# A change to a kernel

A Trainium2 kernel in Tile for eight cores. Each change is traced through the code before it is run; then its result is given, and at the end why.

## The inputs

From the reference program:

~~~python
kernel_name = 'mk_metaformer_d1_conv_nchw256_r4_a75ec5'
_drawn_inputs = setup_float32
def setup_float32(seed: int=0):
    np.random.seed(seed)
    _w = jnp.asarray
    def _rec_inputs():
        import jax
        import jax.numpy as jnp
        _gk = jax.random.key(0)
        x = 7.22e-05 + 1 * jax.random.normal(jax.random.fold_in(_gk, 1), (8, 64, 16, 16), jnp.float32)
        return x
    x = _rec_inputs()
    def _L0_conv_setup():
        import jax, jax.numpy as jnp
        import numpy as np
        key = jax.random.key(0)
        ks = jax.random.split(key, 7)
        B, C, H, W = (8, 64, 16, 16)
        Ck, Cv, Co = (32, 32, 64)
        s = lambda fan_in: 1.0 / np.sqrt(fan_in)
        return {'x': jax.random.normal(ks[0], (B, C, H, W), dtype=jnp.float32), 'w_kq': jax.random.normal(ks[1], (Ck, C), dtype=jnp.float32) * s(C), 'b_kq': jax.random.normal(ks[2], (Ck,), dtype=jnp.float32) * s(C), 'w_v': jax.random.normal(ks[3], (Cv, C), dtype=jnp.float32) * s(C), 'b_v': jax.random.normal(ks[4], (Cv,), dtype=jnp.float32) * s(C), 'w_o': jax.random.normal(ks[5], (Co, Cv), dtype=jnp.float32) * s(Cv), 'b_o': jax.random.normal(ks[6], (Co,), dtype=jnp.float32) * s(Cv)}
    _L0_conv_all = _L0_conv_setup()
    _L0_conv_in = {k: v for k, v in _L0_conv_all.items() if k in ('w_kq', 'b_kq', 'w_v', 'b_v', 'w_o', 'b_o')}
    del _L0_conv_all
    def _L0_ffn_setup():
        import jax, jax.numpy as jnp
        import numpy as np
        N_EXPERTS = 8
        TOP_K = 2
        key = jax.random.key(0)
        ks = jax.random.split(key, 5)
        B, T, C, E, H = (8, 512, 64, 8, 682)
        scale = 1.0 / np.sqrt(C)
        return {'x': jax.random.normal(ks[0], (B, T, C), dtype=jnp.float32), 'router_w': jax.random.normal(ks[1], (E, C), dtype=jnp.float32) * scale, 'w1': jax.random.normal(ks[2], (E, H, C), dtype=jnp.float32) * scale, 'w2': jax.random.normal(ks[3], (E, C, H), dtype=jnp.float32) * (1.0 / np.sqrt(H)), 'w3': jax.random.normal(ks[4], (E, H, C), dtype=jnp.float32) * scale}
    _L0_ffn_all = _L0_ffn_setup()
    _L0_ffn_in = {k: v for k, v in _L0_ffn_all.items() if k in ('router_w', 'w1', 'w2', 'w3')}
    del _L0_ffn_all
    return {'x': x, 'L0_conv_w_kq': _L0_conv_in['w_kq'], 'L0_conv_b_kq': _L0_conv_in['b_kq'], 'L0_conv_w_v': _L0_conv_in['w_v'], 'L0_conv_b_v': _L0_conv_in['b_v'], 'L0_conv_w_o': _L0_conv_in['w_o'], 'L0_conv_b_o': _L0_conv_in['b_o'], 'L0_ffn_router_w': _L0_ffn_in['router_w'], 'L0_ffn_w1': _L0_ffn_in['w1'], 'L0_ffn_w2': _L0_ffn_in['w2'], 'L0_ffn_w3': _L0_ffn_in['w3']}
def setup_float32(seed=0):
    import zlib
    import numpy as np
    out = dict(_drawn_inputs(seed))
    spreads = {}
    factors = {'L0_conv_b_kq': 4.796}
    for name, (base, spread) in spreads.items():
        noise = np.random.default_rng([zlib.crc32(name.encode()), seed]).standard_normal(out[name].shape)
        drawn = base * np.exp(spread * noise) if base else spread * noise
        out[name] = jnp.asarray(drawn.astype(out[name].dtype))
    for name, factor in factors.items():
        out[name] = (out[name] * factor).astype(out[name].dtype)
    return out
def setup_inputs():
    return {k: jnp.asarray(v).astype(jnp.bfloat16) for k, v in setup_float32(0).items()}
~~~

## The kernel

This version passes the check below.

~~~python
from concourse import mybir
F32 = mybir.dt.float32
BF = mybir.dt.bfloat16
ACT = mybir.ActivationFunctionType
OP = mybir.AluOpType
AX = mybir.AxisListType
ENG = mybir.EngineType
NE = 8
NM = 5
MAIN = 640
REM = 42
BASE0 = 0
CORES = ("core_a", "core_b", "hbm")
def input_shard_spec():
    return {
        "x": (CORES, None, None, None),
        "L0_ffn_w1": (CORES, None, None),
        "L0_ffn_w2": (CORES, None, None),
        "L0_ffn_w3": (CORES, None, None),
    }
def kernel(tc, ins, outs):
    nc = tc.nc
    ins = {k: v[tuple(slice(None) for _ in v.shape)] for k, v in ins.items()}
    out = outs[0][:, :, :, :]
    with tc.sbuf_pool(name="sb", bufs=1) as sb:
        wall = [
            sb.tile([128, NE, 384], BF, name="w13a"),
            sb.tile([128, NE, 320], BF, name="w13b"),
            sb.tile([128, NE, 384], BF, name="w2all"),
        ]
        every = sb.tile([64, NE, 256], BF, name="every")
        with tc.collective(
            replica_groups=[list(range(8))], shared_outs=[w[:] for w in wall] + [every[:]], sems=4
        ) as cc:
            with tc.manual_schedule(engines={ENG.PE, ENG.Activation, ENG.DVE, ENG.SP, ENG.Pool}):
                _body(tc, nc, sb, ins, out, cc, wall, every)
CAP = 128
def _body(tc, nc, sb, ins, out, cc, wall, every):
    x = ins["x"].rearrange("b c h w -> (b c) (h w)")
    w1, w3, w2 = (ins["L0_ffn_" + k].rearrange("e r c -> (e r) c") for k in ("w1", "w3", "w2"))
    def bcast(k, dst, src):
        inc = cc.remote_dma_broadcast_einops(dst[:], src, remote_sem=cc.sems[k], repeat="R p f -> S p R f")
        cc.wait_inc(cc.sems[k], inc, acquire=[dst[:]])
    def T(shape, dtype, name):
        return sb.tile(shape, dtype, name=name)
    xs = T([64, 256], BF, "xs")
    wkq = T([32, 64], BF, "wkq")
    wv = T([32, 64], BF, "wv")
    wo = T([64, 32], BF, "wo")
    bkq = T([32, 1], BF, "bkq")
    bv = T([32, 1], BF, "bv")
    bo = T([1, 64], BF, "bo")
    rw = T([8, 64], BF, "rw")
    w13n = [T([128, NM * 64], BF, f"wn{s}") for s in range(2)]
    w13r = [T([64, 64], BF, f"wr{s}") for s in range(2)]
    n2 = T([64, 704], BF, "n2")
    ones2 = T([128, 256], BF, "ones2")
    nc.vector.memset(ones2[:], 1.0)
    for s in range(2):
        nc.vector.memset(w13r[s][:], 0.0)
    nc.vector.memset(n2[:, 682:704], 0.0)
    nc.sync.dma_start(out=xs[:], in_=x)
    nc.scalar.dma_start(out=wkq[:], in_=ins["L0_conv_w_kq"])
    for s, w in enumerate((w1, w3)):
        nc.sync.dma_start(out=w13n[s][:], in_=w[0:MAIN].rearrange("(p m) c -> p (m c)", p=128))
    for s, w in enumerate((w1, w3)):
        nc.sync.dma_start(out=w13r[s][0:REM, :], in_=w[MAIN:682])
    nc.sync.dma_start(out=n2[:, 0:682], in_=w2)
    nc.sync.dma_start(out=rw[:], in_=ins["L0_ffn_router_w"])
    nc.sync.dma_start(out=bo[:], in_=ins["L0_conv_b_o"].unsqueeze(0))
    ident = T([128, 128], BF, "ident")
    nc.gpsimd.affine_select(
        out=ident[:], in_=ones2[:, 0:128], pattern=[[-1, 128]], compare_op=OP.is_equal, fill=0.0, base=0, channel_multiplier=1
    )
    nc.gpsimd.dma_start(out=bkq[:], in_=ins["L0_conv_b_kq"].unsqueeze(1))
    nc.gpsimd.dma_start(out=wo[:], in_=ins["L0_conv_w_o"])
    nc.gpsimd.dma_start(out=wv[:], in_=ins["L0_conv_w_v"])
    nc.gpsimd.dma_start(out=bv[:], in_=ins["L0_conv_b_v"].unsqueeze(1))
    tri = T([128, 128], BF, "tri")
    nc.gpsimd.affine_select(
        out=tri[:], in_=ones2[:, 0:128], pattern=[[1, 128]], compare_op=OP.is_ge, fill=0.0, base=0, channel_multiplier=-1
    )
    slot = T([128, 2 * CAP], BF, "slot")
    nc.gpsimd.iota(slot[:], pattern=[[1, 2 * CAP]], base=1, channel_multiplier=0, allow_small_or_imprecise_dtypes=True)
    w2r = T([128, NE, 64], BF, "w2r")
    nc.gpsimd.memset(w2r[:], 0.0)
    nc.scalar.preload_act_table_set("natural_log_exp_and_others")
    mean64 = T([64, 32], BF, "mean64")
    nc.vector.memset(mean64[:], 1.0 / 64)
    eps6 = T([128, 1], F32, "eps6")
    nc.vector.memset(eps6[:], 1e-6)
    eps5 = T([128, 1], F32, "eps5")
    nc.vector.memset(eps5[:], 1e-5)
    ones = T([1, 128], BF, "ones")
    nc.vector.memset(ones[:], 1.0)
    cen = T([64, 128], BF, "cen")
    for h in range(2):
        nc.vector.tensor_scalar(cen[:, 64 * h : 64 * h + 64], ident[0:64, 0:64], -1.0 / 64, None, op0=OP.add)
    wloc = [T([128, 384], BF, "l0"), T([128, 320], BF, "l1"), T([128, 384], BF, "l2")]
    with tc.psum_pool(name="ps1", bufs=1) as ps1:
        def pa(shape, dtype=F32):
            return ps1.tile(shape, dtype, name="pa", tag="a", bufs=7)
        p_warm = ps1.tile([128, 256], F32, name="p_warm", tag="w", bufs=1)
        def warm(n):
            for _ in range(n):
                nc.tensor.matmul(p_warm[:], lhsT=ident[:], rhs=ones2[:])
        p_xc = pa([64, 256])
        nc.tensor.matmul(p_xc[:], lhsT=cen[:, 0:64], rhs=xs[:])
        p_xc2 = pa([64, 256])
        nc.tensor.matmul(p_xc2[:], lhsT=cen[:, 0:64], rhs=xs[:])
        sq = T([64, 256], BF, "sq")
        nc.scalar.activation(sq[:], p_xc[:], ACT.Square)
        xc = T([64, 256], BF, "xc")
        nc.vector.tensor_copy(xc[:], p_xc2[:])
        p_w = pa([64, 32], BF)
        nc.tensor.transpose(p_w[:, 0:32], wkq[:], ident[0:32, 0:32])
        wkqT = T([64, 32], BF, "wkqT")
        nc.vector.tensor_copy(wkqT[:], p_w[:, 0:32])
        p_var = pa([32, 256])
        nc.tensor.matmul(p_var[:], lhsT=mean64[:], rhs=sq[:])
        p_kq = pa([32, 256])
        nc.tensor.matmul(p_kq[:], lhsT=wkqT[:], rhs=xc[:])
        p_vT = pa([128, 2])
        for i in range(2):
            nc.tensor.matmul(p_vT[:, i : i + 1], lhsT=sq[:, 128 * i : 128 * i + 128], rhs=mean64[:, 0:1])
        lr = T([32, 256], F32, "lr")
        nc.scalar.activation(lr[:], p_var[:], ACT.Ln, bias=eps6[0:32, :])
        r = T([32, 256], F32, "r")
        nc.scalar.activation(r[:], lr[:], ACT.Exp, scale=-0.5)
        lrT = T([128, 2], F32, "lrT")
        nc.scalar.activation(lrT[:], p_vT[:], ACT.Ln, bias=eps6[:])
        rT = T([128, 2], F32, "rT")
        nc.scalar.activation(rT[:], lrT[:], ACT.Exp, scale=-0.5)
        bkq32 = T([32, 1], F32, "bkq32")
        nc.vector.tensor_copy(bkq32[:], bkq[:])
        p_w13 = pa([128, 704], BF)
        for s in range(2):
            o = slice(64 * s, 64 * s + 64)
            for m in range(NM):
                nc.tensor.transpose(p_w13[o, 128 * m : 128 * m + 128], w13n[s][:, 64 * m : 64 * m + 64], ident[:])
        nc.scalar.copy(wloc[0][:], p_w13[:, 0:384])
        bcast(0, wall[0], wloc[0][:])
        p_sm = pa([128, 256], BF)
        nc.tensor.transpose(p_sm[0:32, 0:64], wo[:], ident[0:64, 0:64])
        for i in range(2):
            nc.tensor.transpose(p_sm[:, 128 + 64 * i : 192 + 64 * i], xs[:, 128 * i : 128 * i + 128], ident[0:64, 0:64])
        woT = T([32, 64], BF, "woT")
        nc.scalar.copy(woT[:], p_sm[0:32, 0:64])
        t0 = T([32, 256], BF, "t0")
        nc.vector.tensor_tensor(t0[:], p_kq[:], r[:], op=OP.mult)
        tb = T([32, 256], BF, "tb")
        nc.vector.tensor_scalar(tb[:], t0[:], bkq32[:], None, op0=OP.add)
        p_s = [pa([128, 256]) for _ in range(2)]
        for i in range(2):
            nc.tensor.matmul(p_s[i][:], lhsT=tb[:, 128 * i : 128 * i + 128], rhs=t0[:])
        p_v = pa([128, 136])
        nc.tensor.matmul(p_v[0:64, 0:64], lhsT=wv[:], rhs=woT[:])
        wvoT = T([64, 64], BF, "wvoT")
        nc.scalar.copy(wvoT[:], p_v[0:64, 0:64])
        nc.tensor.transpose(p_sm[0:64, 64:72], rw[:], ident[0:8, 0:8])
        bvb = T([32, 128], BF, "bvb")
        nc.vector.tensor_copy(bvb[:], bv[:].to_broadcast([32, 128]))
        nmx = T([128, 2], F32, "nmx")
        for i in range(2):
            nc.vector.tensor_reduce(nmx[:, i : i + 1], p_s[i][:], axis=AX.X, op=OP.max, negate=True)
        zz = T([128, 2], F32, "zz")
        rz = T([128, 2], F32, "rz")
        et = T([128, 2, 256], BF, "et")
        eT = T([128, 2, 256], BF, "eT")
        for i in range(2):
            nc.scalar.activation(
                et[:, i, :], p_s[i][:], ACT.Exp, bias=nmx[:, i : i + 1], accum_out=zz[:, i : i + 1]
            )
        rw0 = T([64, 8], BF, "rw0")
        nc.vector.tensor_copy(rw0[:], p_sm[0:64, 64:72])
        for s in range(2):
            o = slice(64 * s, 64 * s + 64)
            nc.tensor.transpose(p_w13[o, 640:704], w13r[s][:], ident[0:64, 0:64])
        nc.scalar.copy(wloc[1][:], p_w13[:, 384:704])
        bcast(1, wall[1], wloc[1][:])
        p_vv = pa([128, 2, 64])
        for i in range(2):
            nc.tensor.matmul(p_vv[:, i, :], lhsT=xc[:, 128 * i : 128 * i + 128], rhs=wvoT[:])
        nc.tensor.matmul(p_v[:, 64:128], lhsT=bvb[:], rhs=woT[:], start=True, stop=False)
        nc.tensor.matmul(p_v[:, 64:128], lhsT=ones[:], rhs=bo[:], start=False, stop=True)
        nc.tensor.matmul(p_v[:, 128:136], lhsT=cen[:], rhs=rw0[:])
        vT = T([128, 2, 64], BF, "vT")
        for i in range(2):
            nc.vector.tensor_scalar(vT[:, i, :], p_vv[:, i, :], rT[:, i : i + 1], None, op0=OP.mult)
        t32 = T([128, 2, 64], F32, "t32")
        p_eT = []
        for i in range(2):
            p = pa([128, 2, 128], BF)
            p_eT.append(p)
            for j in range(2):
                nc.tensor.transpose(p[:, j, :], et[:, i, 128 * j : 128 * j + 128], ident[:])
            nc.vector.tensor_copy(eT[:, i, :], p[:].rearrange("p a b -> p (a b)"))
            nc.vector.reciprocal(rz[:, i : i + 1], zz[:, i : i + 1])
        rwT = T([128, 2, 8], BF, "rwT")
        nc.vector.tensor_copy(rwT[:, 0, :], p_v[:, 128:136])
        bb = T([128, 64], F32, "bb")
        nc.vector.tensor_copy(bb[:], p_v[:, 64:128])
        xTb = T([128, 2, 64], F32, "xTb")
        nc.vector.tensor_tensor(
            xTb[:],
            p_sm[:, 128:256].rearrange("p (a c) -> p a c", a=2),
            bb[:].unsqueeze(1).to_broadcast([128, 2, 64]),
            op=OP.add,
        )
        nc.vector.tensor_tensor(rwT[:, 1, :], p_v[:, 128:136], rwT[:, 0, :], op=OP.subtract)
        p_o = []
        for i in range(2):
            p = pa([128, 64])
            p_o.append(p)
            for j in range(2):
                nc.tensor.matmul(
                    p[:], lhsT=eT[:, i, 128 * j : 128 * j + 128], rhs=vT[:, j, :], start=(j == 0), stop=(j == 1)
                )
        for i in range(2):
            nc.vector.scalar_tensor_tensor(
                t32[:, i, :], p_o[i][:], rz[:, i : i + 1], xTb[:, i, :], op0=OP.mult, op1=OP.add
            )
        p_w2 = pa([128, 384], BF)
        for m in range(NM):
            nc.tensor.transpose(p_w2[:, 64 * m : 64 * m + 64], n2[:, m:MAIN:NM], ident[0:64, 0:64])
        for h in range(2):
            nc.tensor.transpose(p_w2[64 * h : 64 * h + 64, 320:384], n2[:, MAIN:704], ident[0:64, 0:64])
        warm(2)
        td = T([128, 2, 2, 64], BF, "td")
        nc.scalar.copy(td[:, :, 0, :], t32[:])
        st = T([128, 2, 6], F32, "st")
        mv = T([128, 2, 2], F32, "mv")
        for i in range(2):
            nc.vector.bn_stats(st[:, i, :], t32[:, i, :])
        nc.vector.tensor_tensor(td[:, :, 1, :], t32[:], td[:, :, 0, :], op=OP.subtract)
        for i in range(2):
            nc.vector.bn_aggr(mv[:, i, :], st[:, i, :])
        p_t = pa([128, 2, 128], BF)
        for i in range(2):
            nc.tensor.transpose(p_t[:, i, :], td[:, i, :, :], ident[:])
        warm(2)
        lr2 = T([128, 2], F32, "lr2")
        nc.scalar.activation(lr2[:], mv[:, :, 1], ACT.Ln, bias=eps5[:])
        rs = T([128, 2], F32, "rs")
        nc.scalar.activation(rs[:], lr2[:], ACT.Exp, scale=-0.5)
        nc.scalar.copy(wloc[2][:], p_w2[:])
        bcast(2, wall[2], wloc[2][:])
        nc.scalar.preload_act_table_set("silu_and_others")
        hlT = T([128, 256], BF, "hlT")
        nc.vector.tensor_copy(hlT[:], p_t[:].rearrange("p a b -> p (a b)"))
        p_l = pa([128, 2, 8])
        for i in range(2):
            for j in range(2):
                nc.tensor.matmul(
                    p_l[:, i, :], lhsT=hlT[:, 128 * i : 128 * i + 128], rhs=rwT[:, j, :], start=(j == 0), stop=(j == 1)
                )
        warm(4)
        tn = T([128, 2, 2, 64], BF, "tn")
        for i in range(2):
            nc.vector.tensor_scalar(
                tn[:, i],
                t32[:, i, :].unsqueeze(1).to_broadcast([128, 2, 64]),
                mv[:, i, 0:1],
                rs[:, i : i + 1],
                op0=OP.subtract,
                op1=OP.mult,
            )
        top = T([128, 2, 8], F32, "top")
        for i in range(2):
            nc.vector.max(top[:, i, :], p_l[:, i, :])
        msk = T([128, 2, 8], BF, "msk")
        nc.vector.tensor_tensor(msk[:], p_l[:], top[:, :, 1:2].to_broadcast([128, 2, 8]), op=OP.is_ge)
        p_c = pa([128, 2, 8])
        nc.tensor.matmul(p_c[:, 0, :], lhsT=tri[:], rhs=msk[:, 0, :])
        nc.tensor.matmul(p_c[:, 1, :], lhsT=tri[:], rhs=msk[:, 1, :], start=True, stop=False)
        nc.tensor.matmul(p_c[:, 1, :], lhsT=ones2[:, 0:128], rhs=msk[:, 0, :], start=False, stop=True)
        p_n = pa([1, 8])
        for i in range(2):
            nc.tensor.matmul(p_n[:], lhsT=ones2[:, 0:1], rhs=msk[:, i, :], start=(i == 0), stop=(i == 1))
        warm(4)
        d = T([128, 2, 8], F32, "d")
        for i in range(2):
            nc.vector.tensor_scalar(
                d[:, i, :], p_l[:, i, :], top[:, i, 0:1], rs[:, i : i + 1], op0=OP.subtract, op1=OP.mult
            )
        th = T([128, 2, 8], F32, "th")
        nc.scalar.activation(th[:], d[:], ACT.Tanh, scale=0.5)
        rank = T([128, 2, 8], F32, "rank")
        nc.vector.tensor_tensor(rank[:], p_c[:], msk[:], op=OP.mult)
        cnt = T([1, 1], mybir.dt.int32, "cnt")
        nc.vector.tensor_reduce(cnt[:], p_n[:], axis=AX.X, op=OP.max)
        P = T([128, 2, NE, CAP], BF, "P")
        def onehot(eng, e, base):
            for i in range(2):
                eng.tensor_scalar(
                    P[:, i, e, :], slot[:, base : base + CAP], rank[:, i, e : e + 1], None, op0=OP.is_equal
                )
        for e in range(6):
            onehot(nc.vector, e, BASE0)
        for e in range(6, 8):
            onehot(nc.gpsimd, e, BASE0)
        den = T([128, 2, 8], F32, "den")
        nc.vector.tensor_scalar(den[:], th[:], -1.0, 1.0, op0=OP.mult, op1=OP.add)
        nc.vector.reciprocal(den[:], den[:])
        ee = T([128, 2, 2, 8], F32, "ee")
        nc.vector.scalar_tensor_tensor(ee[:, 0], th[:], 1.0, den[:], op0=OP.add, op1=OP.mult)
        nc.vector.tensor_tensor(ee[:, 1], ee[:, 0], msk[:], op=OP.mult)
        sums = T([128, 2, 2], F32, "sums")
        nc.vector.tensor_reduce(sums[:], ee[:], axis=AX.X, op=OP.add)
        S = T([128, 2], F32, "S")
        nc.vector.scalar_tensor_tensor(S[:], sums[:, 0], 1e-9, sums[:, 1], op0=OP.mult, op1=OP.add)
        nc.vector.reciprocal(S[:], S[:])
        g = T([128, 2, 8], BF, "g")
        nc.vector.tensor_tensor(g[:], ee[:, 1], S[:].unsqueeze(2).to_broadcast([128, 2, 8]), op=OP.mult)
    for h in range(2):
        o = slice(64 * h, 64 * h + 64)
        nc.gpsimd.tensor_copy(w2r[o, h::2, :], wall[2][o, h::2, 320:384])
    def wcol(e, m):
        return wall[0][:, e, 128 * m : 128 * m + 128] if m < 3 else wall[1][:, e, 128 * (m - 3) : 128 * m - 256]
    units = []
    for q in range(4):
        for e in (2 * q, 2 * q + 1):
            for m in range(NM):
                units.append([(e, wcol(e, m), slice(0, 128), wall[2][:, e, 64 * m : 64 * m + 64], m)])
        units.append(
            [(e, wall[1][:, e, 256:320], slice(64 * (e % 2), 64 * (e % 2) + 64), w2r[:, e, :], NM) for e in (2 * q, 2 * q + 1)]
        )
    NG = 11
    gs = T([128, NE], F32, "gs")
    PT = T([128, NE, 256], BF, "PT")
    X = T([128, NE, CAP], BF, "X")
    hs = T([128, 44, CAP], BF, "hs")
    hm = T([128, 44, CAP], BF, "hm")
    ys = T([128, NE, 64], BF, "ys")
    BUFS = {"h1": 2, "m": 3, "y": 2, "o": 1}
    with tc.psum_pool(name="ps2", bufs=1, reuse_waits="tile") as ps2:
        def gather(q, tag, copy):
            pX = ps2.tile([128, 2, CAP], F32, name="pX", tag=tag, bufs=BUFS[tag])
            for i in range(2):
                nc.tensor.matmul(
                    pX[:], lhsT=tn[:, i], rhs=P[:, i, 2 * q : 2 * q + 2, :], start=(i == 0), stop=(i == 1)
                )
            copy(X[:, 2 * q : 2 * q + 2, :], pX[:])
        def spread(q, copy):
            pT = ps2.tile([128, 2, 2, 128], BF, name="pT", tag="m", bufs=3)
            for e in range(2):
                for i in range(2):
                    nc.tensor.transpose(pT[:, e, i, :], P[:, i, 2 * q + e, :], ident[:])
            copy(PT[:, 2 * q : 2 * q + 2, :], pT[:].rearrange("p a b c -> p a (b c)"))
        def slot_gates():
            pg = ps2.tile([128, NE], F32, name="pg", tag="m", bufs=3)
            for e in range(NE):
                for i in range(2):
                    nc.tensor.matmul(
                        pg[:, e : e + 1], lhsT=P[:, i, e, :], rhs=g[:, i, e : e + 1], start=(i == 0), stop=(i == 1)
                    )
            nc.scalar.copy(gs[:], pg[:])
        def hidden(k):
            p1 = ps2.tile([128, 4, CAP], F32, name="p1", tag="h1", bufs=2)
            p3 = ps2.tile([128, 4, CAP], F32, name="p3", tag="m", bufs=3)
            for a in range(4):
                for e, w, cols, w2s, m in units[4 * k + a]:
                    nc.tensor.matmul(p1[cols, a, :], lhsT=w[0:64], rhs=X[0:64, e, :])
                    nc.tensor.matmul(p3[cols, a, :], lhsT=w[64:128], rhs=X[64:128, e, :])
            u = slice(4 * k, 4 * k + 4)
            nc.scalar.activation(hs[:, u, :], p1[:], ACT.Silu)
            nc.vector.tensor_tensor(hm[:, u, :], p3[:], hs[:, u, :], op=OP.mult)
        pye = {}
        def ymm(k):
            for u in range(4 * k, 4 * k + 4):
                q, j = divmod(u, 11)
                if j == 0:
                    pye[q] = ps2.tile([128, 2, 64], F32, name="p_ye", tag="y", bufs=2)
                for e, w, cols, w2s, m in units[u]:
                    nc.tensor.matmul(
                        pye[q][:, e % 2, :], lhsT=hm[:, u, :], rhs=w2s,
                        start=(j == 0), stop=(m == NM and e % 2 == 1),
                    )
                if j == 10:
                    for e in (2 * q, 2 * q + 1):
                        nc.scalar.mul(ys[:, e, :], pye[q][:, e % 2, :], gs[:, e : e + 1])
        def overflow():
            for e in range(NE):
                onehot(nc.vector, e, CAP - BASE0)
            slot_gates()
            for q in range(4):
                gather(q, "m", nc.vector.tensor_copy)
                spread(q, nc.vector.tensor_copy)
            for k in range(NG):
                hidden(k)
                ymm(k)
            p_f = ps2.tile([128, 2, 64], F32, name="p_f", tag="h1", bufs=2)
            for i in range(2):
                for e in range(NE):
                    nc.tensor.matmul(
                        p_f[:, i, :], lhsT=PT[:, e, 128 * i : 128 * i + 128], rhs=ys[:, e, :],
                        start=(e == 0), stop=(e == NE - 1),
                    )
            nc.vector.tensor_tensor(t32[:], t32[:], p_f[:], op=OP.add)
            nc.vector.tensor_copy(td[:, :, 0, :], t32[:])
            nc.vector.tensor_tensor(td[:, :, 1, :], t32[:], td[:, :, 0, :], op=OP.subtract)
        def combine(q):
            for e in (2 * q, 2 * q + 1):
                nc.tensor.matmul(p_y[0][:], lhsT=ys[:, e, :], rhs=PT[:, e, :], start=False, stop=(e == NE - 1))
        p_y = [None]
        for q, tag in enumerate(("y", "y", "o", "h1")[0:2]):
            gather(q, tag, nc.scalar.copy)
        for k in range(NG):
            hidden(k)
            if k == 0:
                gather(2, "o", nc.scalar.copy)
                gather(3, "y", nc.scalar.copy)
            if k == 1:
                slot_gates()
            if k >= 2:
                ymm(k - 2)
            if k in (2, 4, 6, 8):
                spread(k // 2 - 1, nc.scalar.copy)
            if k == 3:
                p_y[0] = ps2.tile([64, 256], F32, name="p_y", tag="o", bufs=1)
                for j in range(2):
                    for i in range(2):
                        nc.tensor.matmul(
                            p_y[0][:, 128 * i : 128 * i + 128], lhsT=td[:, i, j, :], rhs=ident[:],
                            start=(i == 0 and j == 0), stop=False,
                        )
            if k in (5, 8):
                combine((k - 5) // 3)
        ymm(NG - 2)
        combine(2)
        ymm(NG - 1)
        combine(3)
        p_y = p_y[0]
        yo = T([64, 256], BF, "yo")
        nc.vector.tensor_copy(yo[:], p_y[:])
    bcast(3, every, yo[:])
    o4 = out.rearrange("r c h w -> c r (h w)")
    for i, eng in enumerate((nc.sync, nc.scalar)):
        eng.dma_start(out=o4[32 * i : 32 * i + 32], in_=every[32 * i : 32 * i + 32, :, :])
~~~

## The check

Each version is built for the chip and then run in the instruction-level simulator with its race detector on. The run must end, and the outputs must be finite and agree with the reference within bounds. A version can fail by a data race, a semaphore race, a deadlock, NaN or inf, wrong values, a read of memory that it has not written, or a refusal by the build. The simulator fills memory that was never written with NaN and refuses most reads of bytes that still belong to an earlier tile. Tile gives a tile its slot at its first write; tiles of one tag take their slots in the order in which the code first writes them, while other ready work may be reordered; a deadlock over slots is found when the kernel is built.

## Change 1, to the kernel above

~~~diff
--- before.py
+++ after.py
@@ -289,16 +289,27 @@
         nc.vector.tensor_tensor(rank[:], p_c[:], msk[:], op=OP.mult)
         cnt = T([1, 1], mybir.dt.int32, "cnt")
         nc.vector.tensor_reduce(cnt[:], p_n[:], axis=AX.X, op=OP.max)
-        P = T([128, 2, NE, CAP], BF, "P")
-        def onehot(eng, e, base):
+        class Pass:
+            def __init__(self, name, base, tag):
+                self.base = base
+                self.P = T([128, 2, NE, CAP], BF, name + "P")
+                self.gs = T([128, NE], F32, name + "gs")
+                self.PT = T([128, NE, 256], BF, name + "PT")
+                self.X = T([128, NE, CAP], BF, name + "X")
+                self.hs = T([128, 44, CAP], BF, name + "hs")
+                self.hm = T([128, 44, CAP], BF, name + "hm")
+                self.ys = T([128, NE, 64], BF, name + "ys")
+                self.pye, self.tag = {}, tag
+        one, two = Pass("a", BASE0, "y"), Pass("b", CAP - BASE0, "o")
+        def onehot(z, eng, e):
             for i in range(2):
                 eng.tensor_scalar(
-                    P[:, i, e, :], slot[:, base : base + CAP], rank[:, i, e : e + 1], None, op0=OP.is_equal
+                    z.P[:, i, e, :], slot[:, z.base : z.base + CAP], rank[:, i, e : e + 1], None, op0=OP.is_equal
                 )
         for e in range(6):
-            onehot(nc.vector, e, BASE0)
+            onehot(one, nc.vector, e)
         for e in range(6, 8):
-            onehot(nc.gpsimd, e, BASE0)
+            onehot(one, nc.gpsimd, e)
         den = T([128, 2, 8], F32, "den")
         nc.vector.tensor_scalar(den[:], th[:], -1.0, 1.0, op0=OP.mult, op1=OP.add)
         nc.vector.reciprocal(den[:], den[:])
@@ -326,74 +337,67 @@
             [(e, wall[1][:, e, 256:320], slice(64 * (e % 2), 64 * (e % 2) + 64), w2r[:, e, :], NM) for e in (2 * q, 2 * q + 1)]
         )
     NG = 11
-    gs = T([128, NE], F32, "gs")
-    PT = T([128, NE, 256], BF, "PT")
-    X = T([128, NE, CAP], BF, "X")
-    hs = T([128, 44, CAP], BF, "hs")
-    hm = T([128, 44, CAP], BF, "hm")
-    ys = T([128, NE, 64], BF, "ys")
     BUFS = {"h1": 2, "m": 3, "y": 2, "o": 1}
     with tc.psum_pool(name="ps2", bufs=1, reuse_waits="tile") as ps2:
-        def gather(q, tag, copy):
+        def gather(z, q, tag, copy):
             pX = ps2.tile([128, 2, CAP], F32, name="pX", tag=tag, bufs=BUFS[tag])
             for i in range(2):
                 nc.tensor.matmul(
-                    pX[:], lhsT=tn[:, i], rhs=P[:, i, 2 * q : 2 * q + 2, :], start=(i == 0), stop=(i == 1)
+                    pX[:], lhsT=tn[:, i], rhs=z.P[:, i, 2 * q : 2 * q + 2, :], start=(i == 0), stop=(i == 1)
                 )
-            copy(X[:, 2 * q : 2 * q + 2, :], pX[:])
-        def spread(q, copy):
+            copy(z.X[:, 2 * q : 2 * q + 2, :], pX[:])
+        def spread(z, q, copy):
             pT = ps2.tile([128, 2, 2, 128], BF, name="pT", tag="m", bufs=3)
             for e in range(2):
                 for i in range(2):
-                    nc.tensor.transpose(pT[:, e, i, :], P[:, i, 2 * q + e, :], ident[:])
-            copy(PT[:, 2 * q : 2 * q + 2, :], pT[:].rearrange("p a b c -> p a (b c)"))
-        def slot_gates():
+                    nc.tensor.transpose(pT[:, e, i, :], z.P[:, i, 2 * q + e, :], ident[:])
+            copy(z.PT[:, 2 * q : 2 * q + 2, :], pT[:].rearrange("p a b c -> p a (b c)"))
+        def slot_gates(z):
             pg = ps2.tile([128, NE], F32, name="pg", tag="m", bufs=3)
             for e in range(NE):
                 for i in range(2):
                     nc.tensor.matmul(
-                        pg[:, e : e + 1], lhsT=P[:, i, e, :], rhs=g[:, i, e : e + 1], start=(i == 0), stop=(i == 1)
+                        pg[:, e : e + 1], lhsT=z.P[:, i, e, :], rhs=g[:, i, e : e + 1], start=(i == 0), stop=(i == 1)
                     )
-            nc.scalar.copy(gs[:], pg[:])
-        def hidden(k):
+            nc.scalar.copy(z.gs[:], pg[:])
+        def hidden(z, k):
             p1 = ps2.tile([128, 4, CAP], F32, name="p1", tag="h1", bufs=2)
             p3 = ps2.tile([128, 4, CAP], F32, name="p3", tag="m", bufs=3)
             for a in range(4):
                 for e, w, cols, w2s, m in units[4 * k + a]:
-                    nc.tensor.matmul(p1[cols, a, :], lhsT=w[0:64], rhs=X[0:64, e, :])
-                    nc.tensor.matmul(p3[cols, a, :], lhsT=w[64:128], rhs=X[64:128, e, :])
+                    nc.tensor.matmul(p1[cols, a, :], lhsT=w[0:64], rhs=z.X[0:64, e, :])
+                    nc.tensor.matmul(p3[cols, a, :], lhsT=w[64:128], rhs=z.X[64:128, e, :])
             u = slice(4 * k, 4 * k + 4)
-            nc.scalar.activation(hs[:, u, :], p1[:], ACT.Silu)
-            nc.vector.tensor_tensor(hm[:, u, :], p3[:], hs[:, u, :], op=OP.mult)
-        pye = {}
-        def ymm(k):
+            nc.scalar.activation(z.hs[:, u, :], p1[:], ACT.Silu)
+            nc.vector.tensor_tensor(z.hm[:, u, :], p3[:], z.hs[:, u, :], op=OP.mult)
+        def ymm(z, k):
             for u in range(4 * k, 4 * k + 4):
                 q, j = divmod(u, 11)
                 if j == 0:
-                    pye[q] = ps2.tile([128, 2, 64], F32, name="p_ye", tag="y", bufs=2)
+                    z.pye[q] = ps2.tile([128, 2, 64], F32, name="p_ye", tag=z.tag, bufs=BUFS[z.tag])
                 for e, w, cols, w2s, m in units[u]:
                     nc.tensor.matmul(
-                        pye[q][:, e % 2, :], lhsT=hm[:, u, :], rhs=w2s,
+                        z.pye[q][:, e % 2, :], lhsT=z.hm[:, u, :], rhs=w2s,
                         start=(j == 0), stop=(m == NM and e % 2 == 1),
                     )
                 if j == 10:
                     for e in (2 * q, 2 * q + 1):
-                        nc.scalar.mul(ys[:, e, :], pye[q][:, e % 2, :], gs[:, e : e + 1])
+                        nc.scalar.mul(z.ys[:, e, :], z.pye[q][:, e % 2, :], z.gs[:, e : e + 1])
         def overflow():
             for e in range(NE):
-                onehot(nc.vector, e, CAP - BASE0)
-            slot_gates()
+                onehot(two, nc.vector, e)
+            slot_gates(two)
             for q in range(4):
-                gather(q, "m", nc.vector.tensor_copy)
-                spread(q, nc.vector.tensor_copy)
+                gather(two, q, "m", nc.vector.tensor_copy)
+                spread(two, q, nc.vector.tensor_copy)
             for k in range(NG):
-                hidden(k)
-                ymm(k)
+                hidden(two, k)
+                ymm(two, k)
             p_f = ps2.tile([128, 2, 64], F32, name="p_f", tag="h1", bufs=2)
             for i in range(2):
                 for e in range(NE):
                     nc.tensor.matmul(
-                        p_f[:, i, :], lhsT=PT[:, e, 128 * i : 128 * i + 128], rhs=ys[:, e, :],
+                        p_f[:, i, :], lhsT=two.PT[:, e, 128 * i : 128 * i + 128], rhs=two.ys[:, e, :],
                         start=(e == 0), stop=(e == NE - 1),
                     )
             nc.vector.tensor_tensor(t32[:], t32[:], p_f[:], op=OP.add)
@@ -401,22 +405,28 @@
             nc.vector.tensor_tensor(td[:, :, 1, :], t32[:], td[:, :, 0, :], op=OP.subtract)
         def combine(q):
             for e in (2 * q, 2 * q + 1):
-                nc.tensor.matmul(p_y[0][:], lhsT=ys[:, e, :], rhs=PT[:, e, :], start=False, stop=(e == NE - 1))
+                nc.tensor.matmul(p_y[0][:], lhsT=one.ys[:, e, :], rhs=one.PT[:, e, :], start=False, stop=(e == NE - 1))
         p_y = [None]
         for q, tag in enumerate(("y", "y", "o", "h1")[0:2]):
-            gather(q, tag, nc.scalar.copy)
+            gather(one, q, tag, nc.scalar.copy)
         for k in range(NG):
-            hidden(k)
+            hidden(one, k)
             if k == 0:
-                gather(2, "o", nc.scalar.copy)
-                gather(3, "y", nc.scalar.copy)
+                gather(one, 2, "o", nc.scalar.copy)
+                gather(one, 3, "y", nc.scalar.copy)
             if k == 1:
-                slot_gates()
+                slot_gates(one)
             if k >= 2:
-                ymm(k - 2)
+                ymm(one, k - 2)
             if k in (2, 4, 6, 8):
-                spread(k // 2 - 1, nc.scalar.copy)
+                spread(one, k // 2 - 1, nc.scalar.copy)
             if k == 3:
+                many = nc.values_load(
+                    cnt[0:1, 0:1], engines=[ENG.PE, ENG.Activation, ENG.DVE], min_val=0, max_val=256,
+                    skip_runtime_bounds_check_because="a count of 256 tokens",
+                )
+                with tc.If(many > CAP):
+                    overflow()
                 p_y[0] = ps2.tile([64, 256], F32, name="p_y", tag="o", bufs=1)
                 for j in range(2):
                     for i in range(2):
@@ -426,9 +436,9 @@
                         )
             if k in (5, 8):
                 combine((k - 5) // 3)
-        ymm(NG - 2)
+        ymm(one, NG - 2)
         combine(2)
-        ymm(NG - 1)
+        ymm(one, NG - 1)
         combine(3)
         p_y = p_y[0]
         yo = T([64, 256], BF, "yo")
~~~

### Trace

1. The diff, hunk by hunk.
 - Hunk 1: `class Pass` gives each pass its own P, gs, PT, X, hs, hm, ys, an own `pye` dict and a PSUM tag. `one` has base 0 and tag "y". `two` has base 128 and tag "o". `onehot` takes the pass.
 - Hunk 2: the six old SBUF tiles go. `gather`, `spread`, `slot_gates`, `hidden` and `ymm` take `z`. `p_ye` takes `z.tag` and `BUFS[z.tag]`. `overflow` uses `two`.
 - Hunk 3: `combine` reads `one.ys` and `one.PT`. At k == 3 `values_load` reads `cnt` into PE, Activation and DVE registers, and `tc.If(many > CAP)` wraps `overflow()` ahead of `p_y`.
 - Hunk 4: the tail calls pass `one`.

2. SBUF space. One pass per partition is P 4096, gs 32, PT 4096, X 2048, hs 11264, hm 11264 and ys 1024, or 33824 bytes. Only the second pass is growth. The four shared tiles take 21504, and the rest is a few tens of KiB at most. The total stays far below the roughly 208 KiB that the Trainium skill's SBUF page calls usable.

3. Names. Does any helper still read an old global? `gather` reads `z.P` and `tn`, and writes `z.X`. `spread` reads `z.P` and writes `z.PT`. `slot_gates` reads `z.P` and `g`, and writes `z.gs`. `hidden` reads `z.X`, and writes `z.hs` and `z.hm`. `ymm` reads `z.hm` and `z.gs`, and writes `z.ys`. `p_f` reads `two.PT` and `two.ys`. `combine` reads only `one`. Main calls write `one` and overflow calls write `two`, so no name is left without a writer.

4. First reads inside the branch. `onehot(two, nc.vector, e)` for e = 0..7 and i = 0, 1 fills all of two.P from `slot[:, 128:256]`, which holds 129..256. The iota covers 256 columns, and 256 is exact in bf16. `slot_gates(two)` fills two.gs. The four gathers fill X for experts 0..7, and the four spreads fill PT. `hidden(two, k)` for k = 0..10 writes units 0..43. Unit 10 writes columns 0:64 for expert 0 and 64:128 for expert 1, so p1 and p3 are full before they are read. `ymm(two, k)` follows the hidden of the same k. No byte of `two` is read before its write, and none is read outside the branch, so a skipped branch exposes no NaN.

5. PSUM tags: 2 + 3 + 2 + 1 = 8 banks. Could the branch need a slot held across it? At k = 3 tag "y" has taken gather 0, gather 1, gather 3 and one.pye[0], the last first written by `ymm(one, 0)` at k = 2. That tile stays open until unit 10, which comes in `ymm(one, 2)` at k = 4, after the branch. Overflow asks for no "y" slot, because two.tag is "o". Had it used "y", four p_ye tiles would have met an open one; here they do not.

6. Tag "o" has one slot. Its users in order are gather 2 at k = 0, then two.pye[0..3], then p_y. Gather 2 ends with its scalar copy into one.X. two.pye[0] is first written at unit 0. At unit 10 in `ymm(two, 2)` two `nc.scalar.mul` read it, and unit 11 then opens two.pye[1]. PE waits for ACT, and ACT waits for matmuls already issued. The later changes are at units 22 and 33, and the last tile is read at unit 43. p_y is first written after the branch. The chain has no cycle.

7. Tags "m" and "h1". In the branch "m" takes pg, then pX and pT four times in turn, then p3 eleven times. Each has a reader written directly after it, on ACT or DVE. "h1" takes p1 eleven times and then p_f, which needs the slot of p1 number 9, read by Silu long before. hidden(one, 3) left its p1 and p3 with readers already written before the branch. Slots come round.

8. Accumulation bits. The Trainium skill's PSUM page says a first matmul clears the bits of its whole bank on the quadrants written. one.pye[0] sits half accumulated in a "y" bank while the branch runs. Every group in the branch starts in an "o", "m" or "h1" bank, so the open sum keeps its bits. Within two.pye, `start=(j == 0)` clears once, and the odd expert's first matmul at j = 5 finds clear bits and overwrites. For p_f, i = 1 restarts after i = 0 has ended; the clear leaves data alone. Correct sums follow.

9. Engines. `many` is loaded for PE, Activation and DVE. The branch issues onehots, copies and adds on vector; Silu, `scalar.copy` and `scalar.mul` on scalar; matmuls and transposes on PE. The X and PT copies are `nc.vector.tensor_copy`. No Pool, SP, DMA or remote instruction lies inside, so cores that branch differently still send the same broadcasts. Every SBUF pair in `p3 * hs` mixes PSUM with SBUF, with one PSUM input, which is legal.

10. The count. `p_n` sums the mask over 256 tokens per expert, and `tensor_reduce` writes the maximum to int32 `cnt`, at most 256, inside min_val and max_val. It is written in the first phase, well before k = 3, and the load's wait on it is a tracked dependence.

11. First use of w2r. PE's first outside read of w2r is unit 10, in `ymm(one, 2)` after the branch, while `ymm(two, 2)` inside reads it too. Could a wait inside the branch be trusted by code outside when it was skipped? Pool writes w2r from wall[2] without needing anything from the branch, so the wait can always be met. Whether it is emitted again outside is Tile's task, since Tile generates every wait and treats an If as one unit. The printed lines show nothing that defeats it. The same holds for slot releases on the untaken path.

12. t32 and td. The branch adds p_f to t32 and rewrites both halves of td, hi first and remainder second, on DVE. Earlier readers of t32 are tn, bn_stats and the td copy; earlier readers of td are the p_t transposes. All are written before and tracked. The p_y seed reads td after the branch, so overflow contributions enter through the seed and the first 128 slots through `combine`. The slot ranges 1..128 and 129..256 are disjoint, so no token is counted twice; rank 0 matches neither.

13. Remaining places. `combine(0)` at k = 5 reads one.ys of experts 0 and 1, written by ymm(one, 2) at k = 4, and one.PT from spread 0 at k = 2. `combine(1)` at k = 8 reads units up to 21, done in ymm(one, 5) at k = 7. These orders are unaltered.

14. Weighing. No fault follows from any step. The riskiest new access is two.pye in the single "o" slot amid an open one.pye[0]. It is closed by `tag=z.tag` with "o" and by p_y being opened only after `overflow()`. The residual doubt is the branch's bookkeeping under manual scheduling, which the lines do not show. The forecast is a pass.

Verdict before the run: it passes the check (chance of passing: 72 in 100).

### Result

The version passed the check.

## Why change 1 passed

A near version deadlocked:

~~~text
concourse.bass_interp.DeadlockException: Deadlock detected!
Tile p_ye_590 (needed by I-503, BassTileConditionalBlock from kernel.py::428) is waiting for a slot of tag 'y' of pool 'ps2' (bufs=2); only 1 of that tag's slots is held (by p_ye_471), but this control-flow block can't start until as many are free as its body uses.
If the tiles on a line above must be live at the same time, raise bufs= for their tag or give some of them another tag.
Core 0, ins I-799, InstMatmult from kernel.py::433 deadlocked waiting for instruction I-796, InstTensorCopy from kernel.py::404 to complete in instruction I-799
[cut]
~~~

From that version to this one:

~~~diff
--- before.py
+++ after.py
@@ -291,5 +291,5 @@
         nc.vector.tensor_reduce(cnt[:], p_n[:], axis=AX.X, op=OP.max)
         class Pass:
-            def __init__(self, name, base):
+            def __init__(self, name, base, tag):
                 self.base = base
                 self.P = T([128, 2, NE, CAP], BF, name + "P")
@@ -300,6 +300,6 @@
                 self.hm = T([128, 44, CAP], BF, name + "hm")
                 self.ys = T([128, NE, 64], BF, name + "ys")
-                self.pye = {}
-        one, two = Pass("a", BASE0), Pass("b", CAP - BASE0)
+                self.pye, self.tag = {}, tag
+        one, two = Pass("a", BASE0, "y"), Pass("b", CAP - BASE0, "o")
         def onehot(z, eng, e):
             for i in range(2):
@@ -375,5 +375,5 @@
                 q, j = divmod(u, 11)
                 if j == 0:
-                    z.pye[q] = ps2.tile([128, 2, 64], F32, name="p_ye", tag="y", bufs=2)
+                    z.pye[q] = ps2.tile([128, 2, 64], F32, name="p_ye", tag=z.tag, bufs=BUFS[z.tag])
                 for e, w, cols, w2s, m in units[u]:
                     nc.tensor.matmul(
~~~

The risky place is the `p_ye` allocation in `ymm`, because `with tc.If(many > CAP)` now runs a whole second pass while a tile of the first is open. `ymm(one, 2)` at k = 4 reaches unit 10, the last that uses `one.pye[0]`, and the block comes at k = 3. So one of the two "y" slots is held when the block must start.

The message states the deciding rule: a control-flow block "can't start until as many are free as its body uses". The near version wrote `tag="y", bufs=2` for both passes. Its body therefore used both "y" slots while `p_ye_471` held one; it is `one.pye[0]`, the only `p_ye` tile that the code opens before the block. That tile is released only by work after the block, so neither could move.

Here `tag=z.tag` with `Pass("b", CAP - BASE0, "o")` leaves the body using no "y" slot. The one "o" slot is free at that point: gather 2's tile ends with its copy into `one.X`, and `p_y` is first written after `overflow()`. Inside the block each `two.pye` is read by its two `nc.scalar.mul` before the next opens. The "h1" and "m" tiles written before the block have their readers written before it too. Whether the check's run took the branch is not shown.

On a chip. No chip run of this version is shown, and a pass in the simulator leaves that open.

The trace in hindsight. Steps 5 and 6 decided it: `one.pye[0]` is open over the block and the block takes "o". Step 5's reason for rejecting "y", "four p_ye tiles would have met an open one", names the right conflict but not the block rule, under which the body's slots must be free before it starts.

Step 8's "the odd expert's first matmul at j = 5" is right: m runs 0 to 4 for the even expert, which takes j = 0 to 4. Step 4's "columns 0:64" and 64:128 are partitions of p1 and p3, since `cols` is their first index; that both are full still follows. Step 12's list of earlier readers leaves out the subtract that forms the second half of td from t32 and the first half; it too is written before the block. Recounted, 33824 bytes and 8 banks also hold.

Step 11 rested on Tile's unseen waits across the join; the pass settles that for the simulated runs.

To carry over. When a conditional block is placed between the first write and last read of a PSUM tile, check that every tag whose tiles its body all opens itself has as many slots free at the block's start as the body uses, not merely that slots come round inside it.
